# A change to a kernel

A Trainium2 kernel in raw Bass. Each change is traced through the code before it is run; then its result is given, and at the end why.

## The inputs

From the reference program:

~~~python
kernel_name = 'mk_gps_d2_gnn_r16_1bb50b'
~~~

The reference program's inputs, by name, type and shape:

~~~text
x: float32 [3125, 256]
src: int32 [100000]
dst: int32 [100000]
L0_gnn_W: float32 [256, 256]
L0_gnn_att_src: float32 [4, 64]
L0_gnn_att_dst: float32 [4, 64]
L0_gnn_bias: float32 [256]
L0_mix_ln1_g: float32 [256]
L0_mix_ln1_b: float32 [256]
L0_mix_Wx: float32 [256, 256]
L0_mix_bx: float32 [256]
L0_mix_Wq: float32 [32, 4]
L0_mix_Wk: float32 [32, 4]
L0_mix_Wv: float32 [32, 32]
L0_mix_Wo: float32 [256, 256]
L0_mix_bo: float32 [256]
L0_mix_ln2_g: float32 [256]
L0_mix_ln2_b: float32 [256]
L0_mix_W1: float32 [256, 1024]
L0_mix_b1: float32 [1024]
L0_mix_W2: float32 [1024, 256]
L0_mix_b2: float32 [256]
L0_ffn_Wr: float32 [256, 8]
L0_ffn_br: float32 [8]
L0_ffn_ln_g: float32 [8, 256]
L0_ffn_ln_b: float32 [8, 256]
L0_ffn_W1: float32 [8, 256, 1024]
L0_ffn_b1: float32 [8, 1024]
L0_ffn_W2: float32 [8, 1024, 256]
L0_ffn_b2: float32 [8, 256]
L1_gnn_W1: float32 [256, 512]
L1_gnn_a_src1: float32 [4, 128]
L1_gnn_a_dst1: float32 [4, 128]
L1_gnn_b1: float32 [512]
L1_gnn_W2: float32 [512, 512]
L1_gnn_a_src2: float32 [4, 128]
L1_gnn_a_dst2: float32 [4, 128]
L1_gnn_b2: float32 [512]
L1_gnn_W3: float32 [512, 256]
L1_gnn_a_src3: float32 [1, 256]
L1_gnn_a_dst3: float32 [1, 256]
L1_gnn_b3: float32 [256]
L1_gnn_M1: float32 [256, 256]
L1_gnn_mb1: float32 [256]
L1_gnn_M2: float32 [256, 128]
L1_gnn_mb2: float32 [128]
L1_gnn_M3: float32 [128, 256]
L1_gnn_mb3: float32 [256]
L1_mix_w_qkv: float32 [1536, 256]
L1_mix_w_out: float32 [256, 512]
L1_mix_b_out: float32 [256]
L1_ffn_sW1: float32 [256, 256]
L1_ffn_sb1: float32 [256]
L1_ffn_sW2: float32 [256, 128]
L1_ffn_sb2: float32 [128]
L1_ffn_sW3: float32 [128, 256]
L1_ffn_sb3: float32 [256]
L1_ffn_eW1: float32 [4, 256, 128]
L1_ffn_eb1: float32 [4, 128]
L1_ffn_eW2: float32 [4, 128, 64]
L1_ffn_eb2: float32 [4, 64]
L1_ffn_eW3: float32 [4, 64, 256]
L1_ffn_eb3: float32 [4, 256]
L1_ffn_gW: float32 [256, 4]
L1_ffn_gb: float32 [4]
~~~

## The kernel

This version passes the check below. Parts that the changes do not touch are left out, as marked.

~~~python
from contextlib import ExitStack
import concourse.bass as bass
from concourse import mybir
ALU = mybir.AluOpType
ACT = mybir.ActivationFunctionType
AX_X = mybir.AxisListType.X
F32 = mybir.dt.float32
BF16 = mybir.dt.bfloat16
I32 = mybir.dt.int32
ds = bass.ds
N = 3125
R = 125
T = N // R
# ... lines 14 to 71 left out
def stage_edge_codes(nc, m, X, x_rows, x_in, sums):
    HB = EP // 8
    with Stage(nc, "codes") as s:
# ... lines 75 to 88 left out
        hot, counted, summed, prefix = s.sem("hot"), s.sem("counted"), s.sem("summed"), s.sem("prefix")
# ... lines 90 to 92 left out
        def _(sp):
# ... lines 94 to 102 left out
            sp.wait_ge(summed, 3)
# ... lines 104 to 119 left out
        def _(dve):
# ... lines 121 to 123 left out
            nc.vector.tensor_copy(numbers[:], m.iota[0:R, 0:25].unsqueeze(2).to_broadcast([R, 25, 2]))
# ... lines 125 to 134 left out
            counting = numbers[:].unsqueeze(1).to_broadcast([R, HB // 2, 25, 2])
            with dve.Fori(0, 4) as i:
                for par in range(2):
                    dve.wait_ge(spent, i * 2 + par + 1)
                    for oh, x in ((ohu, wub), (ohv, wvb)):
                        code = x[:, ds((i * 2 + par) * HB, HB)].rearrange("p (x y) -> p x y", y=2).unsqueeze(2).to_broadcast([R, HB // 2, 25, 2])
# ... lines 141 to 146 left out
            nc.vector.tensor_reduce(hist[:], psh[0:25, :, 0:25].rearrange("p n b -> p b n"), AX_X, ALU.add).then_inc(summed, 1)
            dve.wait_ge(prefix, 1)
            nc.vector.tensor_reduce(base[:], psh[0:25, 0, 0:25], AX_X, ALU.add)
            nc.vector.tensor_copy(histT[:], psh[0:25, 1, 0:25]).then_inc(summed, 1)
            dve.wait_ge(prefix, 2)
            nc.vector.drain()
            nc.vector.tensor_scalar(lo[:], psh[0:25, 2, 0:25], base[:, 0:1], None, ALU.add).then_inc(summed, 1)
# ... lines 154 to 157 left out
        def _(pe):
# ... lines 159 to 167 left out
            pe.wait_ge(summed, 1)
            nc.tensor.matmul(psh[0:25, 0, 0:25], m.below[0:25, 0:25], hist[:], start=True, stop=True)
            nc.tensor.transpose(psh[0:25, 1, 0:25], hist[:], m.ident[0:25, 0:25]).then_inc(prefix, 1)
            pe.wait_ge(summed, 2)
# ... lines 172 to 175 left out
class Prepared:
    def __init__(self, W1, ROWS, H, F, J):
        flat, self.H, self.F, self.J = W1.rearrange("p a n -> p (a n)"), H, F, J
        HF, SC, W = H * F, 2 * H, 2 * J + D
# ... lines 180 to 183 left out
        self.both, self.wv = [take(flat, 2 * n).rearrange("p (x n) -> p x n", x=2) for n in (2 * J + HF + SC, D)]
        self.bm, self.bt = take(flat, W)[0:R], take(flat, HF)[0:R]
        self.wg = self.both[:, :, 2 * J:]
        at[0] = 0
        self.wx, self.wb, self.plain, self.att, self.prod = [take(ROWS, 2 * n).rearrange("p (x n) -> p x n", x=2) for n in (D, W, W, HF, HF)]
        self.spread = take(ROWS, 4 * R).rearrange("p (x n) -> p x n", x=4)
    def fold(self, nc):
        HF, SC = self.H * self.F, 2 * self.H
# ... lines 192 to 197 left out
def stage_keys(nc, m, a, K, steps, X, sums, pre):
    G, QK, HF = NW // R, 2 * pre.J, pre.H * pre.F
    W = QK + D
    with Stage(nc, "keys") as s:
# ... lines 202 to 213 left out
        loaded, ready, turned, summed, total, copied = [s.sem(x) for x in ("loaded", "ready", "turned", "summed", "total", "copied")]
        block = s.block()
        @block.sync
        def _(sp):
# ... lines 218 to 222 left out
            for x, v in enumerate((a["L0_gnn_att_src"], a["L0_gnn_att_dst"])):
# ... lines 224 to 234 left out
        def _(dve):
# ... lines 236 to 245 left out
            nc.vector.tensor_copy(steps, m.iota[:, 0:R].unsqueeze(2).to_broadcast([P, R, 2]))
            dve.wait_ge(mix_in, 64)
            nc.vector.tensor_copy(pre.spread[:, 0:2, :], gb[:, 2:4].unsqueeze(2).to_broadcast([P, 2, R]))
            nc.vector.tensor_copy(pre.spread[:, 2:4, :], bx[:].unsqueeze(2).to_broadcast([P, 2, R])).then_inc(spread_ready, 1)
# ... lines 250 to 252 left out
            for x in range(2):
                nc.vector.tensor_scalar(pre.both[:, x, 0:QK], psj[:, x, 0:QK], gb[:, x:x + 1], None, ALU.mult)
                nc.vector.tensor_scalar(pre.wv[:, x, :], psj[:, x, QK:W], gb[:, x:x + 1], None, ALU.mult)
            sums.finish(dve)
            dve.wait_ge(bias_full, 1)
            nc.vector.tensor_copy(pre.bm, pss[0:R, 0, 0:W])
# ... lines 259 to 273 left out
            nc.vector.tensor_reduce(cnt[:], inside[:].rearrange(flat), AX_X, ALU.add).then_inc(summed, 1)
# ... lines 275 to 277 left out
        def _(pe):
            pe.wait_ge(mix_in, 64)
            for x in range(2):
                for k in range(2):
                    last = nc.tensor.matmul(psj[:, x, 0:W], pre.wx[:, k, x * P:(x + 1) * P], pre.wb[:, k, :], start=(k == 0), stop=(k == 1))
            last.then_inc(joined, 1)
            pe.wait_ge(spread_ready, 1)
            for k in range(2):
                nc.tensor.matmul(pss[0:R, 0, 0:W], pre.spread[:, 2 + k, :], pre.wb[:, k, :], start=(k == 0), stop=False)
            pe.wait_ge(copied_plain, 1)
            for x in range(2):
                last = nc.tensor.matmul(pss[0:R, 0, 0:W], pre.spread[:, x, :], pre.plain[:, x, :], start=False, stop=(x == 1))
            last.then_inc(bias_full, 1)
            pe.wait_ge(ready, 1)
            for g in range(G):
                for j, x in enumerate((rel, b)):
# ... lines 294 to 296 left out
            pe.wait_ge(summed, 1)
            nc.tensor.matmul(pss[0:1, 0, 0:1], cnt[:], m.ones[0:R, 0:1], start=True, stop=True).then_inc(total, 1)
        @block.scalar
        def _(act):
            act.wait_ge(joined, 1)
            for x in range(2):
                last = nc.scalar.activation(pre.plain[:, x, :], psj[:, x, 0:W], ACT.Copy)
# ... lines 304 to 320 left out
def stage_counts_mix(nc, m, a, K, steps, ct, ct_out, pre, X, XN, mean, rstd, again, AL, HX, W1, W2):
    H, F, J = pre.H, pre.F, pre.J
    HF, SC, QK, HEADS, KR, MH, HALF = H * F, 2 * H, 2 * J, 8, 4, 8, PAIRS - 6
    SCORES, LAST = QK + HF, 2 * T - 1
    with Stage(nc, "merge") as s:
# ... lines 326 to 335 left out
        ps, pst, psh, psy = s.ps("ps", BANKS), s.ps("pst", 1), s.ps("psh", 2), s.ps("psy", 2)
        hot, full, free = s.sem("hot"), s.sem("full"), s.sem("free")
        fold_done, normed, turned, copied, projected = [s.sem(n) for n in ("fold_done", "normed", "turned", "copied", "projected")]
        gat_out, small_out, stepped, multiplied, exped = [s.sem(n) for n in ("gat_out", "small_out", "stepped", "multiplied", "exped")]
# ... lines 340 to 347 left out
        def _(sp):
            for n in range(TWOS):
                t0, t1 = 2 * n, min(2 * n + 2, T)
                sp.wait_ge(free, 7 * t1)
                tile_dma(sp, m.CTQ[:, :, t0 * R:t1 * R], ct[:, n % 2, :, 0:(t1 - t0) * R], ct_out[n % 2])
        @block.gpsimd
        def _(pool):
            nc.gpsimd.memset(qT[:], 1.0).then_inc(ones_set, 1)
            pool.dma_start(wo[:], a["L0_mix_Wo"].rearrange("(c p) n -> p c n", p=P)).then_inc(wo_in, 16)
            pool.dma_start(right[J:J + 1, :], a["L0_mix_bo"].unsqueeze(0)).then_inc(right_in, 16)
# ... lines 358 to 361 left out
            nc.gpsimd.memset(HX[:, :, :, F:F + 1], 1.0)
            pool.wait_ge(multiplied, 4)
# ... lines 364 to 366 left out
        def _(dve):
            def one_hot(n, part):
                t, ((p0, p1), jobs), c, (oh, c0) = n // 2, HALVES_[n % 2], part // 2, ((ohq, 0), (ohb, 2))[part % 2]
                numbers = steps.unsqueeze(1).to_broadcast([P, p1 - p0, R, 2])
                if n > 1 and part == 0:
                    dve.wait_ge(full, (n - 2) // 2 * 7 + (3 if n % 2 == 0 else 7))
                code = K[:, c0 + c, t, 2 * p0:2 * p1].rearrange("p (x y) -> p x y", y=2).unsqueeze(2).to_broadcast([P, p1 - p0, R, 2])
# ... lines 374 to 376 left out
            def projection(t):
                dve.wait_ge(projected, t + 1)
                nc.vector.tensor_tensor(HX[:, t, :, 0:F], psy[0:R, t % 2, QK:SCORES].rearrange("p (h f) -> p h f", h=H),
                                        pre.bt.rearrange("p (h f) -> p h f", h=H), ALU.add).then_inc(gat_out, 1)
            def softmaxes():
                dve.wait_ge(small_out, T)
                nc.vector.tensor_tensor(mix[:], mix[:], pre.bm[:, 0:QK].unsqueeze(1).to_broadcast([R, T, QK]), ALU.add)
# ... lines 384 to 387 left out
                nc.vector.tensor_tensor(q4, q4, red[:].unsqueeze(3).to_broadcast([R, T, HEADS, KR]), ALU.subtract)
                dve.wait_ge(multiplied, 1)
# ... lines 390 to 392 left out
                dve.wait_ge(multiplied, 2)
                nc.vector.tensor_tensor(k, k, pst[0:R, 0, R:R + J].unsqueeze(1).to_broadcast([R, T, J]), ALU.subtract)
# ... lines 395 to 398 left out
                nc.vector.tensor_tensor(k, k, again.unsqueeze(2).to_broadcast([R, T, J]), ALU.mult).then_inc(stepped, 1)
            def values():
                nc.vector.tensor_reduce(red[:], q4, AX_X, ALU.add)
                nc.vector.drain()
                nc.vector.reciprocal(red[:], red[:])
                nc.vector.drain()
                nc.vector.tensor_tensor(q4, q4, red[:].unsqueeze(3).to_broadcast([R, T, HEADS, KR]), ALU.mult)
                dve.wait_ge(multiplied, 3)
                nc.vector.reciprocal(inv[:], psy[0:J, 1, 0:1])
                nc.vector.drain()
                nc.vector.tensor_scalar(kx[:], psy[0:J, 0, 0:D], inv[:, 0:1], None, ALU.mult).then_inc(stepped, 1)
                dve.wait_ge(multiplied, 4)
# ... lines 411 to 413 left out
                dve.wait_ge(multiplied, 6)
# ... lines 415 to 424 left out
            def beat(e):
                if e + 3 < T:
                    hidden_norm(e + 3)
                if e % U == 0 and e < T:
# ... lines 429 to 431 left out
                    nc.vector.tensor_tensor(X[:, g, :], X[:, g, :], b2[:].unsqueeze(1).to_broadcast([R, U, D]), ALU.add)
# ... lines 433 to 463 left out
        def _(pe):
            def count(t, j, windows):
# ... lines 466 to 472 left out
                for x, w in enumerate(windows):
# ... lines 474 to 496 left out
            def softmaxes():
                pe.wait_ge(stepped, 1)
                nc.tensor.transpose(pst[0:J, 0, 0:R], kmax[:], m.ident[0:R, 0:R]).then_inc(multiplied, 1)
                pe.wait_ge(stepped, 2)
                nc.tensor.matmul(pst[0:R, 0, R:R + J], m.ones[0:J, 0:R], diag[:], start=True, stop=True).then_inc(multiplied, 1)
            def key_sums(tiles):
# ... lines 503 to 508 left out
                if tiles[-1] == T - 1:
                    last.then_inc(multiplied, 1)
            def values():
# ... lines 512 to 518 left out
                last.then_inc(multiplied, 1)
# ... lines 520 to 522 left out
                last.then_inc(multiplied, 1)
# ... lines 524 to 527 left out
                last.then_inc(multiplied, 1)
            def turn_queries(g):
                if g > 1:
                    pe.wait_ge(q_moved, g + 1)
                for j, t in enumerate(FOURS[g]):
                    last = nc.tensor.transpose(psh[0:J, g % 2, j * R:(j + 1) * R], q[:, t, :], m.ident[0:R, 0:R])
                last.then_inc(q_turned, 1)
            def mixed(g):
# ... lines 536 to 542 left out
                for j, t in enumerate(FOURS[g]):
# ... lines 544 to 573 left out
            for n in range(2 * T):
                t, jobs = n // 2, HALVES_[n % 2][1]
                for i, (j, windows) in enumerate(jobs):
# ... lines 577 to 600 left out
        def _(act):
# ... lines 602 to 648 left out
            for n in range(2 * T):
                t, jobs = n // 2, HALVES_[n % 2][1]
                for i, (j, windows) in enumerate(jobs):
# ... lines 652 to 666 left out
                if n == SUMMED:
                    act.wait_ge(q_turned, 1)
                    nc.scalar.activation(kxT[:].rearrange("p c j -> p (c j)"), pst[:, 0, 0:2 * J], ACT.Copy).then_inc(q_moved, 1)
                    act.wait_ge(multiplied, 5)
# ... lines 671 to 682 left out
def await_counts(eng, ct_out):
    for n, x in enumerate(ct_out):
        eng.wait_ge(x, 32 * len(range(n, TWOS, 2)))
def stage_counts_general(nc, m, wstart_rows, ct_out):
    BLOCKS = (EDGES + CAP - 1) // CAP
    with Stage(nc, "general") as s:
# ... lines 689 to 696 left out
        ps = s.ps("ps", 7)
# ... lines 698 to 701 left out
        def dve_part(dve):
            nc.vector.memset(tiny[:], TINY)
            dve.wait_ge(starts_in, 16)
            floor_div(nc, offw[:], m.pcol[0:R, 0:1].to_broadcast([R, R]), T * QW)
# ... lines 706 to 717 left out
            with dve.Fori(0, T) as t:
                dve.wait_ge(out, t * 32 + 32)
                nc.vector.memset(nl[:], 0.0).then_inc(zeroed, 1)
                with dve.Fori(0, BLOCKS) as r:
                    dve.wait_ge(loaded, t * (16 * BLOCKS) + r * 16 + 16)
                    nc.vector.tensor_tensor(relq[:], e[:, :, 0].unsqueeze(1).to_broadcast([P, T, 2]),
                                            wstart[:, ds(t * T, T)].unsqueeze(2).to_broadcast([P, T, 2]), ALU.subtract)
                    nc.vector.drain()
                    nc.vector.tensor_tensor(ohb[:], e[:, :, 1].unsqueeze(2).to_broadcast([P, 2, R]), iota.unsqueeze(1).to_broadcast([P, 2, R]), ALU.is_equal)
                    for c in range(2):
                        last = nc.vector.tensor_tensor(ohq[:, :, c], relq[:, :, c].unsqueeze(2).to_broadcast([P, T, QW]),
                                                       iota.unsqueeze(1).to_broadcast([P, T, QW]), ALU.is_equal)
# ... lines 730 to 747 left out
        def pe_part(pe):
            with pe.Fori(0, T) as t:
                with pe.Fori(0, BLOCKS) as r:
                    pe.wait_ge(hot, t * BLOCKS + r + 1)
                    for j, windows in JOBS:
                        for x, w in enumerate(windows):
# ... lines 754 to 782 left out
class Stats:
# ... lines 784 to 790 left out
    def finish(self, dve):
# ... lines 792 to 804 left out
        nc.vector.reciprocal(self.rstd, self.std[:])
        if self.again is not None:
# ... lines 807 to 811 left out
            nc.vector.reciprocal(self.again, self.std[:])
# ... lines 813 to 835 left out
        ps = s.ps("ps", U)
# ... lines 837 to 893 left out
        ps = s.ps("ps", 2 * MC)
# ... lines 895 to 922 left out
class RowProducts:
# ... lines 924 to 928 left out
        self.ps = s.ps("ps", 3 * len(outs))
        self.staged, self.full = s.sem("staged"), s.sem("full")
        self.free = [s.sem(f"free{n}") for n in range(readers)]
    def bank(self, k, o):
        return RING3[k] * len(self.outs) + o
    def psum(self, k, o):
        return self.ps[0:R, self.bank(k, o), 0:self.outs[o][0]]
# ... lines 936 to 947 left out
    def multiply(self, pe):
# ... lines 949 to 952 left out
        with pe.Fori(0, T // U) as i:
            for k in range(U):
# ... lines 955 to 958 left out
                for o, (width, rhs) in enumerate(self.outs):
                    for c, right in enumerate(rhs):
# ... lines 961 to 969 left out
def stage_gat_project(nc, m, g, feed, KC, w, att_s, att_d, bias, AL, HX, kept=None, ahead=None, folds=None):
    H, G, F = g.heads, HX.shape[2], HX.shape[3] - 1
    HF = G * F
    PARTS = max(HF // 256, 1)
    HP, WP = G // PARTS, HF // PARTS
    SC = 2 * H // PARTS
    from_rows = feed.shape[0] == N
    with Stage(nc, g.name + "p") as s:
# ... lines 978 to 984 left out
        ps = s.ps("ps", 3 * PARTS)
        loaded, folded, bias_in = s.sem("loaded"), s.sem("folded"), s.sem("bias_in")
        parts = KC if folds is not None else KC + 2
# ... lines 988 to 998 left out
        def _(sp):
            if folds is None:
                weights(sp)
                for j, x in enumerate((att_s, att_d)):
# ... lines 1003 to 1016 left out
        def _(pool):
            nc.gpsimd.memset(HX[:, :, :, F:F + 1], 1.0)
# ... lines 1019 to 1025 left out
        def _(pe):
# ... lines 1027 to 1045 left out
            if not from_rows:
                pe.wait_ge(loaded, 16 * parts)
# ... lines 1048 to 1051 left out
            else:
                turn(0, 0)
                pe.wait_ge(loaded, 16 * parts)
# ... lines 1055 to 1064 left out
        def _(dve):
            if folds is not None:
                nc.vector.tensor_copy(wt[:, :, :, WP:WP + SC], folds.rearrange("p c (x n) -> p c x n", x=PARTS)).then_inc(folded, 1)
            else:
                dve.wait_ge(loaded, 16 * parts)
# ... lines 1070 to 1080 left out
            with dve.Fori(0, T // U) as i:
                for k in range(U):
                    t = i * U + k
                    wait_apart(dve, s.tick, full, t + 1 + U)
                    nc.vector.tensor_tensor(HX[:, ds(t, 1), :, 0:F].rearrange("p o (x h) f -> p (o x) h f", x=PARTS),
# ... lines 1086 to 1100 left out
GROUPS = [(0, 9, 3, 3), (9, 8, 2, 4), (17, 8, 2, 4)]
NG = len(GROUPS)
TURN = 6
def stage_gat_attend(nc, m, g, AL, HX, OUT, X=None, spare=None):
    H, F, HG = g.heads, g.feat, min(g.heads, 2)
    PASSES, UT, BODY = H // HG, HG * T, HG * TURN
    LOOPED = 4 if HG == 2 else 3
    W = HG * F
    with Stage(nc, g.name + "a") as s:
# ... lines 1110 to 1114 left out
        raw, rec = s.sb("raw", [R, 2, HG, F + 1]), s.sb("rec", [R, 2, HG])
        y = s.sb("y", [R, 2, W])
        if g.out == "elu":
            low = s.sb("low", [R, 2, W])
# ... lines 1119 to 1129 left out
        def spread_bank(h, c):
            banks, per = GROUPS[c][2:]
            side = (h * NG + c) % 2
            return pst[0:R, 3 * side:3 * side + banks, 0:per * R]
# ... lines 1134 to 1188 left out
        def _(dve):
# ... lines 1190 to 1209 left out
            def invert(q, i, k):
                p = (q + k // HG) % 2
                dve.wait_ge(copied, (tile_of(q, i, k) + 1) * HG + 2)
                nc.vector.reciprocal(rec[:, p, :], raw[:, p, :, F]).then_inc(inverted, 1)
# ... lines 1214 to 1235 left out
        def _(act):
# ... lines 1237 to 1245 left out
            def weights(q, i, k, c):
                gi = unit(q, i, k) * NG + c
                a0, n, banks, per = GROUPS[c]
# ... lines 1249 to 1251 left out
                nc.scalar.activation(wt[:, side, 0:n * R].rearrange("p (b n) -> p b n", b=banks),
                                     pst[0:R, 3 * side:3 * side + banks, 0:per * R], ACT.Copy).then_inc(weighted, 1)
            def rows(q, i, k):
# ... lines 1255 to 1258 left out
                nc.scalar.activation(raw[:, (q + k // HG) % 2, k % HG, :], pso[0:R, unit(q, 0, k) % 2, 0:F + 1], ACT.Copy).then_inc(copied, 1)
# ... lines 1260 to 1272 left out
            def step(q, i, k):
# ... lines 1274 to 1284 left out
                if g.out == "elu" and (k - 3) % HG == HG - 1 and not before_all(q, i, k - 3):
                    low_part(q, i, k - 3)
            units(act, step, True)
            if g.out == "elu":
# ... lines 1289 to 1293 left out
        def _(pool):
            nc.gpsimd.tensor_scalar(cd[:], AL[:, H:2 * H, :], 0.8, None, ALU.mult).then_inc(offset_ready, 1)
            def rows(q, i, p, gp):
                t = i * 2 + p
                yt = y[:, gp, :] if g.out != "plain" else cols(OUT[:, ds(t, 1), :])
                pool.wait_ge(inverted, q * T + t + 1)
                if g.out == "elu" and not (q == 0 and isinstance(i, int) and i == 0):
                    wait_apart(pool, s.tick, y_out[gp], (i + (q * T + p) // 2) * 32)
                nc.gpsimd.tensor_tensor(yt.rearrange("p (h f) -> p h f", h=HG), raw[:, gp, :, 0:F],
                                        rec[:, gp, :].unsqueeze(2).to_broadcast([R, HG, F]), ALU.mult).then_inc(rows_free, 1)
                nc.gpsimd.drain()
                if g.out == "elu":
                    nc.gpsimd.tensor_scalar(low[:, gp, :], yt, 0.0, -3e38, ALU.min, ALU.max).then_inc(low_ready, 1)
                    nc.gpsimd.tensor_scalar(yt, yt, 3e38, 0.0, ALU.min, ALU.max)
                    nc.gpsimd.drain()
                    nc.gpsimd.tensor_scalar(yt, yt, -1.0, 1.0, ALU.add, ALU.mult)
                    nc.gpsimd.drain()
                    pool.wait_ge(low_exp, q * T + t + 1)
                    nc.gpsimd.tensor_tensor(yt, yt, low[:, gp, :], ALU.add)
                    nc.gpsimd.drain()
                if g.out == "relu":
                    nc.gpsimd.tensor_scalar(yt, yt, 3e38, 0.0, ALU.min, ALU.max)
                    nc.gpsimd.drain()
                    xt = cols(X[:, ds(t, 1), q * W:(q + 1) * W])
                    nc.gpsimd.tensor_tensor(xt, xt, yt, ALU.add)
                    nc.gpsimd.drain()
                elif g.out == "elu":
                    tile_dma(pool, OUT[ds(t * R, R), q * W:(q + 1) * W], yt, y_out[gp])
# ... lines 1322 to 1329 left out
            if g.out == "elu":
# ... lines 1331 to 1333 left out
        def _(pe):
# ... lines 1335 to 1337 left out
            def turn(q, i, k, c):
                gi = unit(q, i, k) * NG + c
                a0, n, banks, per = GROUPS[c]
# ... lines 1341 to 1343 left out
                for j in range(n):
                    col = (j % per) * R
                    last = nc.tensor.transpose(pst[0:R, 3 * side + j // per, col:col + R], x[:, ring(q, k), (a0 + j) * R:(a0 + j + 1) * R],
                                               m.ident[0:R, 0:R])
                last.then_inc(turned, 1)
            def gather(q, i, k, c):
# ... lines 1350 to 1355 left out
                for j in range(n):
                    a = a0 + j
                    last = nc.tensor.matmul(pso[0:R, unit(q, 0, k) % 2, 0:F + 1], wt[:, side, j * R:(j + 1) * R], HX[:, a, q * HG + k % HG, :],
# ... lines 1359 to 1367 left out
            for h in range(H):
                for c, (a0, n, banks, per) in enumerate(GROUPS):
# ... lines 1370 to 1372 left out
                    bank = spread_bank(h, c)
                    for j in range(n):
                        last = nc.tensor.transpose(bank[:, j // per, (j % per) * R:(j % per + 1) * R], AL[:, h, a0 + j:a0 + j + 1].to_broadcast([R, R]),
# ... lines 1376 to 1384 left out
def stage_gat_sums(nc, m, g, AL, HX, OUT, X=None, spare=None, ct_out=()):
    S, G, F = g.heads, HX.shape[2], HX.shape[3] - 1
    J = 1 if F == P else 2
    NS, NU, GR, XR, CR, YR = G // J * T, G * T, G // J, 2 * J + 1, 3 if spare is None else 4, 4 if g.out == "elu" else 2
    W, per, CH = J * (F + 1), 3, 8
    parts = [(0, R)] if J == 1 else [(0, 64), (64, R)]
    tiles = [range(per * c, per * c + per if c < CH - 1 else T) for c in range(CH)]
    most = 4
    with Stage(nc, g.name + "a") as s:
# ... lines 1394 to 1399 left out
        raw, rec = s.sb("raw", [R, J, T, F + 1]), s.sb("rec", [R, J, T])
        if g.out == "elu":
            y = s.sb("y", [R, YR, most, F])
            low = s.sb("low", [R, 2, most, F])
        ends, least, both = s.sb("ends", [R, 2 * S]), s.sb("least", [R, S]), s.sb("both", [R, 2 * S])
# ... lines 1405 to 1411 left out
        ps = s.ps("ps", 8)
# ... lines 1413 to 1417 left out
        risen, weighed, multiplied, summed, moved, divided = [s.sem(n) for n in ("risen", "weighed", "multiplied", "summed", "moved", "divided")]
# ... lines 1419 to 1427 left out
        def pieces(c):
            found = [(t, (t - tiles[c][0]) * W, k, 0, F + 1) for t in tiles[c] if t < per * CH for k in range(len(parts))]
            if c < 2 and J == 1:
                cut = 512 - per * W
                found.append((T - 1, per * W, 0) + ((0, cut), (cut, W))[c])
            elif c < 2:
                found.append((T - 1, per * W - c * (F + 1), c, 0, F + 1))
            return found
        def sections(n):
            return [(a0, a0 + k) for a0, k, _, _ in GROUPS] if n < 2 else [(0, T)]
        def upto(n, k=0):
            return sum(len(sections(i)) for i in range(n)) + k + 1
        def row_bank(h, c):
            banks, width = GROUPS[c][2:]
            side = (h * NG + c) % 2
            return ps[0:R, 3 * side:3 * side + banks, 0:width * R]
        def row_cols(h, c):
            a0, n, banks, _ = GROUPS[c]
            return grow[:, h, a0 * R:(a0 + n) * R].rearrange("p (b n) -> p b n", b=banks)
        @block.sync
        def _(sp):
            await_counts(sp, ct_out)
            for m_ in range(NS):
                if m_ == CR and S > 1:
                    sp.wait_ge(rows_ready, 1)
                    sp.dma_start(m.RW, turned[:]).then_inc(rows_kept, 16)
                    sp.wait_ge(rows_kept, 16)
                if m_ >= CR:
                    sp.wait_ge(weighed, upto((m_ - CR + 1) * J) - 1)
                h, j = (m_ // T + 1) * J + (m_ % T - CR) // 5, (m_ % T - CR) % 5
                if CR <= m_ % T < CR + 5 * J and h < S:
                    sp.dma_start(grow[25 * j:25 * (j + 1), h, :], m.RW[h * T:(h + 1) * T].rearrange("t r -> (t r)").partition_broadcast(25)).then_inc(rows_in[h], 16)
                sb = m_ % T
                tile_dma(sp, ct[:, m_ % CR, :], m.CT[sb * R:(sb + 1) * R], ct_in[m_ % CR])
        @block.gpsimd
        def _(pool):
            nc.gpsimd.memset(under[:], UNDER).then_inc(stepped, 1)
            if g.out == "elu":
                for n in range(G * CH):
                    gr, c = n // CH, n % CH
                    t0, t1 = tiles[c][0], tiles[c][-1] + 1
                    pool.wait_ge(y_ready, n + 1)
                    tile_dma(pool, OUT[t0 * R:t1 * R, gr * F:(gr + 1) * F].rearrange("(t p) f -> p t f", p=R), y[:, n % YR, 0:t1 - t0, :], y_out[n % YR])
                for k in range(YR):
                    pool.wait_ge(y_out[k], 32 * (G * CH // YR))
        @block.vector
        def _(dve):
            def prepare():
                nc.vector.tensor_reduce(ends[:, 0:S], AL[:, 0:S, :], AX_X, ALU.max)
                nc.vector.tensor_reduce(least[:], AL[:, 0:S, :], AX_X, ALU.min)
                nc.vector.drain()
                nc.vector.tensor_scalar(ends[:, S:2 * S], least[:], -1.0, None, ALU.mult).then_inc(stepped, 1)
                dve.wait_ge(crossed, 1)
                nc.vector.tensor_reduce(end[:], ps[0:2 * S, 0, 0:R], AX_X, ALU.max)
                nc.vector.drain()
                nc.vector.tensor_scalar(diag[:], m.ident[0:2 * S, 0:2 * S], end[:, 0:1], None, ALU.mult).then_inc(stepped, 1)
                dve.wait_ge(crossed, 2)
                nc.vector.tensor_copy(both[:], ps[0:R, 1, 0:2 * S])
                nc.vector.drain()
                nc.vector.tensor_tensor(middle[:], both[:, 0:S], both[:, S:2 * S], ALU.subtract)
                nc.vector.tensor_tensor(wide[:], both[0:1, 0:S], both[0:1, S:2 * S], ALU.add)
                nc.vector.drain()
                nc.vector.tensor_scalar(middle[:], middle[:], 0.5, None, ALU.mult)
                nc.vector.tensor_reduce(wide[:, 0:1], wide[:], AX_X, ALU.max)
                nc.vector.drain()
                nc.vector.tensor_tensor(far[:], AL[:, S:2 * S, :], middle[:].unsqueeze(2).to_broadcast([R, S, T]), ALU.add)
                nc.vector.tensor_tensor(near[:], AL[:, 0:S, :], middle[:].unsqueeze(2).to_broadcast([R, S, T]), ALU.subtract)
                nc.vector.tensor_scalar(wide[:, 0:1], wide[:, 0:1], SPAN, None, ALU.is_gt)
                nc.vector.drain()
                nc.vector.tensor_scalar(far[:], far[:], SPAN / 2, None, ALU.min).then_inc(stepped, 1)
                nc.vector.tensor_scalar(near[:], near[:], SPAN / 2, -SPAN / 2, ALU.min, ALU.max).then_inc(stepped, 1)
                nc.vector.tensor_tensor(m.flag[:], m.flag[:], wide[:, 0:1], ALU.max)
            def weigh(n):
                gr, sb, j = place(n)
                h, step = head(gr, j), n // J
                dve.wait_ge(ct_in[step % CR], 32 * (step // CR + 1))
                for k, (a, b) in enumerate(sections(n)):
                    dve.wait_ge(risen, upto(n, k))
                    part = x[:, n % XR, a * R:b * R]
                    nc.vector.scalar_tensor_tensor(out=part, in0=part, scalar=flat[:, h, sb:sb + 1], in1=ct[:, step % CR, a * R:b * R],
                                                   op0=ALU.add, op1=ALU.mult).then_inc(weighed, 1)
# ... lines 1509 to 1525 stand in the diff
                    nc.vector.tensor_scalar(low[:, n % 2, 0:t1 - t0, :], yt, 0.0, None, ALU.min).then_inc(low_ready, 1)
                else:
                    nc.vector.drain()
                    xt = X[:, t0:t1, cols]
                    nc.vector.scalar_tensor_tensor(out=xt, in0=yt, scalar=0.0, in1=xt, op0=ALU.max, op1=ALU.add).then_inc(divided, 1)
            def elu(gr, c):
                n, t0, t1 = gr * CH + c, tiles[c][0], tiles[c][-1] + 1
                yt = y[:, n % YR, 0:t1 - t0, :]
                dve.wait_ge(low_exp, n + 1)
                nc.vector.scalar_tensor_tensor(out=yt, in0=low[:, n % 2, 0:t1 - t0, :], scalar=-1.0, in1=yt, op0=ALU.add, op1=ALU.max).then_inc(y_ready, 1)
            prepare()
            if S > 1:
                dve.wait_ge(turned_ready, 1)
                nc.vector.tensor_copy(turned[:], ps[0:S * T, 6, 0:R]).then_inc(rows_ready, 1)
            for h in range(1, J):
                for c in range(NG):
                    dve.wait_ge(spread, h * NG + c + 1)
                    nc.vector.tensor_copy(row_cols(h, c), row_bank(h, c)).then_inc(row_dve, 1)
            dve.wait_ge(factors, 1)
            for n in range(NU + XR + CH + 2):
                if n < NU:
                    weigh(n)
                for gr in range(GR):
                    c = n - last(gr) - XR + J
                    if g.out == "elu" and 0 <= c - 2 < CH:
                        elu(gr, c - 2)
                    if 0 <= c < CH:
                        for j in range(J):
                            divide(gr, c, j)
        @block.scalar
        def _(act):
            def rise_part(n, a, b):
                gr, sb, j = place(n)
                h = head(gr, j)
                nc.scalar.activation(x[:, n % XR, a * R:b * R], grow[:, h, a * R:b * R], ACT.Relu, bias=minus[:, h, sb:sb + 1],
                                     scale=steep[:, h, sb:sb + 1]).then_inc(risen, 1)
            def rise(n):
                gr, sb, j = place(n)
                h = head(gr, j)
                if n >= XR:
                    act.wait_ge(multiplied, (n - XR) // J + 1)
                if h >= J and sb == 0:
                    act.wait_ge(rows_in[h], 80)
                elif j > 0 and n == j:
                    act.wait_ge(row_dve, j * NG)
                for a, b in sections(n):
                    rise_part(n, a, b)
            def move(gr, c):
                if gr > 0 and c == 0:
                    act.wait_ge(divided, gr * CH * J)
                if c < CH - 1:
                    act.wait_ge(summed, gr * (CH - 1) + c + 1)
# ... lines 1578 to 1585 stand in the diff
                        done = nc.scalar.activation(raw[a:b, j, t, f0:f1], ps[64 * j:64 * j + b - a, c, col + k * (F + 1):col + k * (F + 1) + f1 - f0], ACT.Copy)
                done.then_inc(moved, 1)
            def lower(gr, c):
                n = gr * CH + c
                act.wait_ge(low_ready, n + 1)
                part = low[:, n % 2, 0:len(tiles[c]), :]
                nc.scalar.activation(part, part, ACT.Exp).then_inc(low_exp, 1)
            act.wait_ge(stepped, 4)
            nc.scalar.activation(far[:], far[:], ACT.Exp, bias=under[:], scale=0.8).then_inc(far_ready, 1)
            act.wait_ge(stepped, 5)
            nc.scalar.activation(flat[:], near[:], ACT.Exp, bias=under[:], scale=0.2)
            nc.scalar.activation(steep[:], near[:], ACT.Exp)
            nc.scalar.drain()
            nc.scalar.activation(minus[:], flat[:], ACT.Copy, scale=-1.0).then_inc(factors, 1)
            for c in range(NG):
                act.wait_ge(spread, c + 1)
                nc.scalar.activation(row_cols(0, c), row_bank(0, c), ACT.Copy).then_inc(row_act, 1)
                nc.scalar.drain()
                rise_part(0, *sections(0)[c])
            for n in range(1, NU + XR + CH):
                if n < NU:
                    rise(n)
# ... lines 1608 to 1614 stand in the diff
                    if g.out == "elu" and (0 if gr < GR - 1 else CH - 2) <= c < CH:
                        lower(gr, c)
        @block.tensor
        def _(pe):
            pe.wait_ge(stepped, 2)
            nc.tensor.transpose(ps[0:2 * S, 0, 0:R], ends[:], m.ident[0:R, 0:R]).then_inc(crossed, 1)
            pe.wait_ge(stepped, 3)
            nc.tensor.matmul(ps[0:R, 1, 0:2 * S], m.ones[0:2 * S, 0:R], diag[:], start=True, stop=True).then_inc(crossed, 1)
            pe.wait_ge(far_ready, 1)
            if S > 1:
                nc.tensor.transpose(ps[0:S * T, 6, 0:R], far[:].rearrange("p s t -> p (s t)"), m.ident[0:R, 0:R]).then_inc(turned_ready, 1)
            for h in range(J):
                for c, (a0, n, banks, width) in enumerate(GROUPS):
                    k = h * NG + c - 2
                    if k >= NG:
                        pe.wait_ge(row_dve, k - NG + 1)
                    elif k >= 0:
                        pe.wait_ge(row_act, k + 1)
                    bank = row_bank(h, c)
                    for j in range(n):
                        done = nc.tensor.transpose(bank[:, j // width, (j % width) * R:(j % width + 1) * R], far[:, h, a0 + j:a0 + j + 1].to_broadcast([R, R]),
                                                   m.ident[0:R, 0:R])
                    done.then_inc(spread, 1)
            pe.wait_ge(row_act, NG)
            if J > 1:
                pe.wait_ge(row_dve, (J - 1) * NG)
            if S > 1:
                pe.wait_ge(rows_ready, 1)
            def product(step, i, j, c, t, col, k, f0, f1):
                gr, sb = step // T, step % T
                a, b = parts[k]
                col += k * (F + 1)
                return nc.tensor.matmul(ps[64 * j:64 * j + b - a, c, col:col + f1 - f0], x[:, (step * J + j) % XR, t * R + a:t * R + b],
                                        HX[:, sb, gr * J + j, f0:f1], start=(sb == 0 and i == 0), stop=(sb == T - 1), skip_group_check=True)
            for step in range(2 // J):
                for q in range(NG):
                    a0, a1 = sections(0)[q]
                    pe.wait_ge(weighed, upto(step * J + J - 1, q))
                    for c in range(CH):
                        for i, piece in enumerate(pieces(c)):
                            if a0 * R < piece[0] * R + R <= a1 * R:
                                for j in range(J):
                                    done = product(step, i, j, c, *piece)
                done.then_inc(multiplied, 1)
            for step in range(2 // J, NS - 2):
                gr, sb = step // T, step % T
                pe.wait_ge(weighed, upto(step * J + J - 1))
                for c in range(CH):
                    if sb == 0 and gr > 0:
                        pe.wait_ge(moved, (gr - 1) * CH + c + 1)
                    for i, piece in enumerate(pieces(c)):
                        for j in range(J):
                            done = product(step, i, j, c, *piece)
                    if c == CH - 1:
                        done.then_inc(multiplied, 1)
                    elif sb == T - 1:
                        done.then_inc(summed, 1)
            for c in range(CH):
                for step in (NS - 2, NS - 1):
                    if c == 0:
                        pe.wait_ge(weighed, upto(step * J + J - 1))
                    for i, piece in enumerate(pieces(c)):
                        for j in range(J):
                            done = product(step, i, j, c, *piece)
                if c == CH - 1:
                    done.then_inc(multiplied, 2)
                else:
                    done.then_inc(summed, 1)
def stage_dense(nc, m, a, ROWS, X, back, mean, rstd):
    with Stage(nc, "dense") as s:
        s.sems.append(back)
        w1, w2, w3 = s.sb("w1", [P, 2, 2 * P]), s.sb("w2", [P, 2, P]), s.sb("w3", [P, D])
        b1, b2 = s.sb("b1", [P, 2]), s.sb("b2", [P, 1])
        xT, r1, r2 = s.sb("xT", [P, 2, 2, 4 * R]), s.sb("r1", [P, 2, 2, 4 * R]), s.sb("r2", [P, 2, 4 * R])
        pst, psh, psy = s.ps("pst", 2), s.ps("psh", 3), s.ps("psy", 3)
        loaded, turned, left_in, right_in = s.sem("loaded"), s.sem("turned"), s.sem("left_in"), s.sem("right_in")
        first, first_out, second, second_out, third, added = [s.sem(n) for n in ("first", "first_out", "second", "second_out", "third", "added")]
        sums = Stats(nc, s, mean, rstd)
        NGR = len(FOURS)
        block = s.block()
# ... lines 1695 to 1704 left out
        def _(pe):
            def turn(g):
# ... lines 1707 to 1709 left out
                for c in range(2):
                    for x, t in enumerate(FOURS[g]):
# ... lines 1712 to 1729 left out
            def layer3(g):
                pe.wait_ge(second_out, g + 1)
                for x, t in enumerate(FOURS[g]):
# ... lines 1733 to 1787 left out
def stage_add_row(nc, name, vectors, X, more=None):
    with Stage(nc, name) as s:
# ... lines 1790 to 1793 left out
        def _(sp):
            for j, v in enumerate(vectors):
                sp.dma_start(vt[:, j, :], v.partition_broadcast(R)).then_inc(loaded, 16)
        @block.vector
        def _(dve):
# ... lines 1799 to 1802 left out
            for j in range(len(vectors)):
                nc.vector.tensor_tensor(X, X, vt[:, j, :].unsqueeze(1).to_broadcast([R, T, D]), ALU.add)
                nc.vector.drain()
class SmallProduct:
    def __init__(self, nc, s, m, q, K, rows, X, banks=None):
# ... lines 1808 to 1812 left out
        self.moved, self.full, self.free = s.sem("q_moved"), s.sem("sum_full"), s.sem("sum_free")
# ... lines 1814 to 1818 left out
    def multiply(self, pe):
        nc, K = self.nc, self.K
        def turn(g):
            if g > 1:
                pe.wait_ge(self.moved, g - 1)
            for j, t in enumerate(FOURS[g]):
                last = nc.tensor.transpose(self.pst[0:K, g % 2, j * R:(j + 1) * R], self.q[:, t, :], self.m.ident[0:R, 0:R])
            last.then_inc(self.turned, 1)
        def multiply(g):
            pe.wait_ge(self.moved, g + 1)
            for j, t in enumerate(FOURS[g]):
# ... lines 1830 to 1839 left out
    def move(self, act):
        act.wait_ge(self.ones_set, 1)
        for g, tiles in enumerate(FOURS):
            act.wait_ge(self.turned, g + 1)
            if g > 2:
                act.wait_ge(self.full, FOURS[g - 3][-1] + 1)
            n = len(tiles) * R
            self.nc.scalar.activation(self.qT[0:self.K, g % 3, 0:n], self.pst[0:self.K, g % 2, 0:n], ACT.Copy).then_inc(self.moved, 1)
# ... lines 1848 to 1851 left out
def stage_norm_logits(nc, m, name, rows, mean, rstd, outT, w, b, E, PR, kept=None):
    RINGS = 4
    with Stage(nc, name) as s:
        wt, bt = s.sb("w", [P, 2, E]), s.sb("b", [R, E])
        xn = s.sb("xn", [R, RINGS, D]) if kept is None else None
        ps, psl = s.ps("ps", RINGS), s.ps("psl", 1)
# ... lines 1858 to 1866 left out
        def _(dve):
# ... lines 1868 to 1873 left out
            nc.vector.tensor_tensor(PR, psl[0:R, 0, 0:T * E].rearrange("p (t e) -> p t e", t=T), bt[:].unsqueeze(1).to_broadcast([R, T, E]), ALU.add)
# ... lines 1875 to 1901 left out
class GateMath:
# ... lines 1903 to 1906 left out
    def spread(self, x):
        return x.unsqueeze(2).to_broadcast([R, T, self.E])
# ... lines 1909 to 1911 left out
    def compute(self, dve):
        nc, PR, E, GATE, PICK = self.nc, self.PR, self.E, self.GATE, self.PICK
        wide = [R, T, E]
        drain = nc.vector.drain
        def divide(x):
# ... lines 1917 to 1919 left out
            nc.vector.reciprocal(self.red[:], self.red[:])
# ... lines 1921 to 1930 left out
        for e in range(E):
            pe_ = PR[:, :, e:e + 1].to_broadcast(wide)
# ... lines 1933 to 1936 left out
            if e < E - 1:
                after = [R, T, E - 1 - e]
                nc.vector.tensor_tensor(self.cmp[:, :, e + 1:], PR[:, :, e:e + 1].to_broadcast(after), PR[:, :, e + 1:], ALU.is_equal)
# ... lines 1940 to 1978 left out
def stage_route(nc, m, XN, AGAIN, GATE, PICK, TOKEN, PLACE, WGT, EID):
    E = 8
    with Stage(nc, "route") as s:
# ... lines 1982 to 1988 left out
        ps, psi = s.ps("ps", 2), s.ps("psi", 1)
# ... lines 1990 to 2015 left out
        def _(dve):
# ... lines 2017 to 2047 left out
            nc.vector.tensor_tensor(pos[:], pos[:], base[:].to_broadcast(wide), ALU.add)
# ... lines 2049 to 2056 left out
            for j, x in enumerate((low, high)):
                nc.vector.tensor_tensor(same[:], x[:], best[:, j:j + 1, :].to_broadcast(wide), ALU.is_equal)
# ... lines 2059 to 2069 left out
            for c in range(2):
                tile, value = intile[:, c, :, 0, :], m.place1[0:R].rearrange("p (c t) -> p c t", c=2)[:, c, :]
                tiles, lanes = [R, T, NT], [R, T, ET]
                nc.vector.tensor_tensor(tile, lane[:, c, :].unsqueeze(2).to_broadcast(tiles), m.iota[0:R, 0:NT].unsqueeze(1).to_broadcast(tiles), ALU.is_equal)
                nc.vector.tensor_tensor(inlane[:, c], best[:, c, :].unsqueeze(2).to_broadcast(lanes), m.iota[0:R, 0:ET].unsqueeze(1).to_broadcast(lanes), ALU.is_equal)
                drain()
                nc.vector.tensor_tensor(intile[:, c, :, 1, :], tile, gate[:, c, :].unsqueeze(2).to_broadcast(tiles), ALU.mult)
                drain()
                nc.vector.tensor_tensor(tile, tile, value.unsqueeze(2).to_broadcast(tiles), ALU.mult).then_inc(placed, 1)
# ... lines 2079 to 2100 left out
def stage_routed(nc, m, EID, TOKEN, PLACE, WGT, small, w1, WB, w_in, loads, GATE, b2, X, mean, rstd, layers):
# ... lines 2102 to 2104 left out
    with Stage(nc, "moe") as s:
# ... lines 2106 to 2116 left out
        for n, (w, att_s, att_d, fold_to) in enumerate(layers):
# ... lines 2118 to 2129 left out
        def _(sp):
# ... lines 2131 to 2141 left out
            for j in range(NT):
# ... lines 2143 to 2145 left out
                if j in FOLD_LOADS:
                    wt, att, arrived, w, att_s, att_d, _ = folding[FOLD_LOADS.index(j)]
                    sp.dma_start(wt, w.rearrange("(c p) n -> p c n", p=P)).then_inc(arrived, 16)
                    for x, v in enumerate((att_s, att_d)):
# ... lines 2150 to 2156 left out
            for k, g in enumerate(groups):
# ... lines 2158 to 2226 left out
        def _(dve):
# ... lines 2228 to 2256 left out
            for k, g in enumerate(groups):
# ... lines 2258 to 2267 left out
        def _(act):
# ... lines 2269 to 2275 left out
            sm_rows.move(act)
            sums.root(act)
def stage_linear_attention(nc, m, a, xT, WEFF, vectors, X):
# ... lines 2279 to 2281 left out
    with ExitStack() as cc:
        DOTS = cc.enter_context(nc.sbuf_tensor("lin_DOTS" + Names.tag, [P, PAIRS, P], F32))[:]
        with Stage(nc, "lina") as s:
# ... lines 2285 to 2287 left out
            both, eps = s.sb("both", [R, 2, HEADS]), s.sb("eps", [R, 1])
            ps, psd = s.ps("ps", 6), s.ps("psd", 1)
# ... lines 2290 to 2294 left out
            def _(sp):
                for c in range(2):
                    sp.dma_start(wkv[:, c], a["w_kvT"][c * P:(c + 1) * P]).then_inc(loaded, 16)
                for j, v in enumerate(vectors):
# ... lines 2299 to 2325 left out
            def _(dve):
# ... lines 2327 to 2333 left out
                nc.vector.tensor_tensor(blocks, blocks, wm[:].unsqueeze(2).to_broadcast([P, 4 * HEADS, DH]), ALU.subtract).then_inc(centred, 1)
# ... lines 2335 to 2337 left out
                def scale(t):
# ... lines 2339 to 2341 left out
                    nc.vector.reciprocal(both[:, t % 2, :], both[:, t % 2, :])
# ... lines 2343 to 2345 left out
                    nc.vector.tensor_tensor(kv[:, t % 3, 0].rearrange("p (h f) -> p h f", f=DH), ps[0:R, 2 * (t % 3), 0:IN].rearrange("p (h f) -> p h f", f=DH),
                                            both[:, t % 2, :].unsqueeze(2).to_broadcast([R, HEADS, DH]), ALU.mult).then_inc(k_ready, 1)
# ... lines 2348 to 2378 left out
        with Stage(nc, "linb") as s:
            wq, wo = s.sb("wq", [P, PAIRS, D]), s.sb("wo", [P, PAIRS, D])
            mo = s.sb("mo", [P, PAIRS, D])
            ps, psw = s.ps("ps", PAIRS), s.ps("psw", 2)
            loaded, full, moved, done = s.sem("loaded"), s.sem("full"), s.sem("moved"), s.sem("done")
# ... lines 2384 to 2389 left out
            def _(pe):
# ... lines 2391 to 2393 left out
                pe.wait_ge(moved, PAIRS)
# ... lines 2395 to 2397 left out
                last.then_inc(done, 1)
            @block.scalar
            def _(act):
                for x in range(PAIRS):
                    act.wait_ge(full, x + 1)
                    nc.scalar.activation(mo[:, x, :], ps[:, x, 0:D], ACT.Copy).then_inc(moved, 1)
                act.wait_ge(done, 1)
                nc.scalar.activation(WEFF, psw[:, :, 0:D], ACT.Copy)
def stage_rows_add(nc, m, name, parts, X, KEEP=None, kept=None):
    with Stage(nc, name) as s:
        loaded = s.sem("loaded")
        rhs, loads = [], []
        for j, (xT, c, w) in enumerate(parts):
# ... lines 2411 to 2415 left out
        rp = RowProducts(nc, s, [(xT, c) for xT, c, _ in parts], [(D, rhs)], 1, lambda pe: pe.wait_ge(loaded, 16 * len(loads)))
# ... lines 2417 to 2439 left out
def stage_last_ffn(nc, m, a, xT, PR, X, OUT, GB):
    E, PAIRS_ = 4, 2
    with Stage(nc, "ffn") as s:
# ... lines 2443 to 2474 left out
        def _(sp):
# ... lines 2476 to 2480 left out
            late = [(w2[:], a["L1_ffn_sW2"].rearrange("(c p) n -> p c n", p=P)), (b2[:], a["c_sb2"]), (c2[:], a["c_eb2"]),
                    (w3[:], a["L1_ffn_sW3"]), (e3[:], a["L1_ffn_eW3"].rearrange("(x o) p n -> (o p) x n", o=2)),
                    (b3[0:E, :], a["L1_ffn_eb3"]), (b3[E:E + 1, :], a["L1_ffn_sb3"].unsqueeze(0))]
# ... lines 2484 to 2488 left out
            for n, (moved, n0, n1) in enumerate(((2, 0, EARLY), (len(FOURS), EARLY, N))):
                sp.wait_ge(gate_moved, moved)
# ... lines 2491 to 2507 left out
        def _(pe):
            def layer(j, n):
# ... lines 2510 to 2514 left out
                for c, lhs in enumerate(left):
# ... lines 2516 to 2533 left out
            def turn(g):
                if g > 0:
                    pe.wait_ge(gate_moved, g)
                for x, t in enumerate(FOURS[g]):
# ... lines 2538 to 2609 left out
def build(nc, a, out):
# ... lines 2611 to 2625 left out
    with ExitStack() as ctx:
# ... lines 2627 to 2642 left out
        def networks(general):
# ... lines 2644 to 2652 left out
            with ExitStack() as cx:
# ... lines 2654 to 2693 left out
                g1, g2, g3 = Gat("g1", 4, P, "elu", 4), Gat("g2", 4, P, "elu", 4), Gat("g3", 1, D, "plain", 2)
# ... lines 2695 to 2773 left out
~~~

## The check

Each version is built for the chip and then run in the instruction-level simulator with its race detector on. The run must end, and the outputs must be finite and agree with the reference within bounds. A version can fail by a data race, a semaphore race, a deadlock, NaN or inf, wrong values, a read of memory that it has not written, or a refusal by the build. The simulator fills memory that was never written with NaN and refuses most reads of bytes that still belong to an earlier tile.

## Change 1, to the kernel above

~~~diff
--- before.py
+++ after.py
@@ -1509,17 +1509,34 @@
             def divide(gr, c, j):
                 n, t0, t1 = (gr * CH + c) * J + j, tiles[c][0], tiles[c][-1] + 1
                 cols = slice((gr * J + j) * F, (gr * J + j + 1) * F)
-                dve.wait_ge(moved, gr * CH + c + 1)
-                nc.vector.reciprocal(rec[:, j, t0:t1], raw[:, j, t0:t1, F])
-                nc.vector.drain()
-                over = rec[:, j, t0:t1].unsqueeze(2).to_broadcast([R, t1 - t0, F])
+                straight = g.out == "elu" and gr == GR - 1
+                if not straight:
+                    dve.wait_ge(moved, gr * CH + c + 1)
+                    nc.vector.reciprocal(rec[:, j, t0:t1], raw[:, j, t0:t1, F])
+                    nc.vector.drain()
+                    over = rec[:, j, t0:t1].unsqueeze(2).to_broadcast([R, t1 - t0, F])
+                else:
+                    if c < CH - 1:
+                        dve.wait_ge(summed, gr * (CH - 1) + c + 1)
+                    else:
+                        dve.wait_ge(multiplied, NS)
+                        dve.wait_ge(moved, gr * CH + 2)
+                        nc.vector.reciprocal(rec[:, j, T - 1:T], raw[:, j, T - 1:T, F])
+                    bank = ps[0:R, c, 0:per * W].rearrange("p (t w) -> p t w", t=per)
+                    nc.vector.reciprocal(rec[:, j, t0:t0 + per], bank[:, :, F])
+                    nc.vector.drain()
                 if g.out == "plain":
                     nc.vector.tensor_tensor(OUT[:, t0:t1, cols], raw[:, j, t0:t1, 0:F], over, ALU.mult).then_inc(divided, 1)
                     return
                 yt = y[:, n % YR, 0:t1 - t0, :] if g.out == "elu" else raw[:, j, t0:t1, 0:F]
                 if g.out == "elu" and n >= YR:
                     dve.wait_ge(y_out[n % YR], 32 * (n // YR))
-                done = nc.vector.tensor_tensor(yt, raw[:, j, t0:t1, 0:F], over, ALU.mult)
+                if straight:
+                    if c == CH - 1:
+                        nc.vector.tensor_scalar(yt[:, per, :], raw[:, j, T - 1, 0:F], rec[:, j, T - 1:T], None, ALU.mult)
+                    done = nc.vector.tensor_tensor(yt[:, 0:per, :], bank[:, :, 0:F], rec[:, j, t0:t0 + per].unsqueeze(2).to_broadcast([R, per, F]), ALU.mult)
+                else:
+                    done = nc.vector.tensor_tensor(yt, raw[:, j, t0:t1, 0:F], over, ALU.mult)
                 if g.out == "elu":
                     done.then_inc(divided, 1)
                     nc.vector.drain()
@@ -1578,8 +1595,9 @@
                 else:
                     act.wait_ge(multiplied, (gr + 1) * T)
                 t0, n = tiles[c][0], per
+                rest = g.out == "elu" and gr == GR - 1
                 for j in range(J):
-                    for k, (a, b) in enumerate(parts):
+                    for k, (a, b) in enumerate(() if rest else parts):
                         done = nc.scalar.activation(raw[a:b, j, t0:t0 + n, :], ps[64 * j:64 * j + b - a, c, 0:n * W].rearrange("p (t w) -> p t w", t=n)[:, :, k * (F + 1):(k + 1) * (F + 1)], ACT.Copy)
                     for t, col, k, f0, f1 in pieces(c)[n * len(parts):]:
                         a, b = parts[k]
@@ -1608,7 +1626,8 @@
                 for gr in range(GR):
                     if n == last(gr) + XR - J:
                         for c in range(CH):
-                            move(gr, c)
+                            if not (g.out == "elu" and gr == GR - 1 and c > 1):
+                                move(gr, c)
                             if g.out == "elu" and gr == GR - 1 and c > 1:
                                 lower(gr, c - 2)
                     c = n - last(gr) - XR
~~~

### Trace

1. The diff in order, without judgement.
 - `divide`: new flag `straight = g.out == "elu" and gr == GR - 1`. The old branch keeps `moved`, `rec` and `raw`. The new branch waits on `summed` or `multiplied`/`moved`, and reads `ps` bank c directly into `rec`.
 - `divide`, product: `yt[:, 0:per, :]` comes from the bank. For c == CH-1, `yt[:, per, :]` comes from `raw[:, j, T - 1, 0:F]`.
 - `move`: with `rest`, the bulk copies of the last group vanish and the tail pieces stay.
 - Scalar loop: `move(GR-1, c)` runs only for c = 0 and 1.

2. Constants for g1 and g2: heads 4, F = 128, so J = 1, G = GR = 4, T = 25, NS = NU = 100, XR = 3, W = 129, per = 3, CH = 8. `parts` is one piece, (0, 125). `tiles[7]` is 21..24 and every other entry has three tiles. `cut` = 512 - 387 = 125. The tail of tile 24 is columns 387:512 of bank 0 (f 0..124) and columns 387:391 of bank 1 (f 125..128). g3 is "plain", so both flags are false and its path is unchanged.

3. Does `summed` carry the right count? In groups 0..2 the PE gives 7 increments each at sb = 24, which makes 21. The final loop adds one per c = 0..6 after both steps 98 and 99. `gr * (CH - 1) + c + 1` is 22 for c = 0, 25 for c = 3 and 28 for c = 6. Each is reached by the step-99 matmul of that same bank. The Trainium skill (TensorE) says matmuls complete in program order, so the last one's increment covers the bank. The count closes.

4. Bank 7: `multiplied` receives 1 for each of steps 0..97, which is 98, and then 2, giving 100 = NS. The increment is on the final matmul of bank 7. `pieces(7)` holds tiles 21, 22 and 23 only, which matches the three-tile `bank` view.

5. Who writes the tile 24 row? `move(3,0)` has `for k, (a, b) in enumerate(())`, so only `pieces(0)[3:]` runs: raw[.., 24, 0:125] from bank 0 columns 387:512. `move(3,1)` writes 125:129 from bank 1 columns 387:391. `done` is bound each time by the tail copy. `moved` stands at 3 * 8 = 24 after groups 0..2, so these two make 26. `dve.wait_ge(moved, gr * CH + 2)` is 26 and covers both halves, including the denominator at f = 128. PE's own waits on `moved` peak at 2 * 8 + 8 = 24, so dropping six increments starves nobody there.

6. Could the tail copies overwrite raw tile 24 while group 2 still reads it? `move(3,0)` keeps `act.wait_ge(divided, 24)`. Divides 0..23 each increment once, and divide(2,7) is number 24. The overwrite is ordered.

7. Shapes. `ps[0:R, c, 0:387]` becomes [125, 3, 129]; column 128 gives [125, 3], matching `rec[:, j, t0:t0 + 3]`. `bank[:, :, 0:F]` is [125, 3, 128], as are the broadcast and `yt[:, 0:3, :]`. For c = 7, t0 = 21, `yt[:, 3, :]` and raw tile 24 are [125, 128], with a [125, 1] scalar. The product has one PSUM input and one SBUF input, both fp32, which the Trainium skill (PSUM) allows for VectorE. The columns match those the old `move` copied.

8. Same-engine hazards. Both reciprocals for c = 7 precede `nc.vector.drain()`, and the products follow it. `yt` is written by two instructions; `done.then_inc(divided, 1)` is followed by another drain before `low` reads `yt`. The `yt` slot is still guarded by `y_out[n % YR]`, placed before either write. For n = 31 that is slot 3 at 32 * 7, the completion of output 27. Nothing is left open here.

9. Is there a cycle? Scalar now does move 0, move 1, lower 0, ..., lower 5 in one iteration, then lowers 6 and 7 later. Lower(c) needs divide(c), which needs `summed` from PE. For c ≥ 2, elu(c-2) precedes divide(c) and needs lower(c-2). Divide(7) needs elu(5), hence lower 5, and `moved` 26, which Scalar gave before lower 0. `last(gr)` is not printed, but the scheduling expressions using it are unchanged. Divide(3,0) also needs the last `weighed`; the old `moved` wait depended on that same final product. No cycle appears.

10. Is a PSUM bank accessed by two engines together? After `summed` = 22, VectorE reads bank 0 columns 0..386 while ScalarE may read columns 387..511. Nothing orders these two reads, and bank 1 is alike at `summed` = 23. The Trainium skill (PSUM) says ACT and DVE reads on one bank × quadrant collide on silicon, even at disjoint columns. So this is a real hardware exposure. The check is the simulator's race detector, and the question is whether read against read counts there. No written byte is involved and the values cannot differ by order. In `stage_keys` of the passing kernel, ScalarE copies `psj[:, x, 0:W]` after `joined` while VectorE also reads `psj[:, x, 0:QK]`. The VectorE wait there is left out, so this only hints that such pairs are tolerated. The point stays a risk.

11. Does PE write a bank under a direct read? After bank c's last product PE moves to c + 1 and never returns, since group 3 is the last. The tail matmuls of banks 0 and 1 belong to `pieces(0)` and `pieces(1)` and precede their `summed` increments. No write meets a read inside the stage. The stage exit code is left out.

12. Weighing. Values, counts, shapes and slots all close. The riskiest new access is the direct bank read by VectorE: the `summed` wait orders it against PE, while against ScalarE's tail copy in banks 0 and 1 it is unordered but read-only on both sides. The forecast is a pass, with a bank conflict report as the chief alternative.

Verdict before the run: it passes the check (chance of passing: 76 in 100).

### Result

The version failed with a data race.

~~~text
PsumBankConflict: PSUM bank conflict (core 0): Activation READ(g1a_ps) and the earlier DVE READ(g1a_ps) both use PSUM bank 0, partitions 0-31, and nothing orders them: the earlier instruction is DVE instruction #1594 and engine Activation is only synchronized with DVE instructions through #1593.
Prior Instruction I-23876 : DVE Reciprocal wait:S[g1a_summed]>=22 out=[dt.float32@g1a_rec_set:[[25, 125], [1, 3]]] in=[dt.float32@g1a_ps_set+128:[[4096, 125], [129, 3]]] 
Current Instruction I-24278 : ACT Activation wait:S[g1a_summed]>=22 out=[dt.float32@g1a_raw_set+3096:[[3225, 125], [1, 125]]] in=[dt.float32@g1a_ps_set+387:[[4096, 125], [1, 125]], 0, 1, 0] func=ActivationFunctionType.Copy  update:S[g1a_moved]++1
~~~

## Trying a fix

Step 10 found it: `divide(3, 0)` and the tail copy of `move(3, 0)` both wait only for `g1a_summed` >= 22, then read bank 0; bank 1 repeats this at 23. Waiting for `moved` 25 and 26 puts the direct reads after the tail copies.

~~~diff
--- before.py
+++ after.py
@@ -1519,4 +1519,6 @@
                     if c < CH - 1:
                         dve.wait_ge(summed, gr * (CH - 1) + c + 1)
+                        if c < 2:
+                            dve.wait_ge(moved, gr * CH + c + 1)
                     else:
                         dve.wait_ge(multiplied, NS)
~~~

`move(3, 0)` and `move(3, 1)` raise `moved` to 25 and 26 on their only reads of banks 0 and 1, so both VectorE reads of each bank follow them. ScalarE needs only `divided` 24 and `summed` 22 and 23 there, none of which waits for `divide(3, 0)`, so no cycle arises. Banks 2 to 7 have no ScalarE read in the last group. The left-out stage exit, now behind VectorE's last bank reads, is the remaining risk. Chance of passing: 90 in 100.

The patched version passed the check.

The run confirms the patch under the check; the patched version was not run on a chip. The patch cures the fault. It gives up the overlap of VectorE's reads of banks 0 and 1 with ScalarE's tail copies, and keeps the direct reads of all eight banks. The cause's "both wait only for `g1a_summed` >= 22" is false: ScalarE also waits for `divided` 24. The wait for `moved` 26 at c = 7 is now redundant.

## Why change 1 failed

The rule that decides the case, in the message and in the Trainium skill (PSUM), is that two engines on one bank × quadrant collide, reads against reads and disjoint columns included. A shared wait on `summed` orders each reader after the PE, not after the other reader's read of the bank, and `act.wait_ge(divided, gr * CH * J)` covers only the divides of earlier groups. Before the change, `divide` read only `raw` after `moved`, so ScalarE alone read the last group's sums from these banks. On a chip, accesses that overlap in time would raise `PSUM_COLLISION` and mostly return wrong data.

The trace in hindsight. Step 10 found the exact pair, bank and semaphore values and cited the right rule, then noted that "No written byte is involved" and asked whether read against read counts in the check. The result settles that: it does. The rule is about simultaneous access, so unchanged bytes do not help, and "the values cannot differ by order" leaves out that colliding readers get wrong data.

The comfort taken from `stage_keys` was unsound. The printed `dve.wait_ge(bias_full, 1)` comes after VectorE's `psj` reads, so it does not order them. Whether those reads come after ScalarE's copy depends on omitted lines, so nothing was shown to be tolerated. Step 12 repeated the error of step 10 when it weighed the pair as "unordered but read-only on both sides".

Step 5 counted `moved` rightly, and the patched version uses those same two increments, 25 and 26, to order the reads.

To carry over. When a change lets a second engine read a PSUM bank directly, list every other engine's remaining access to that bank and quadrant and require that semaphore waits, directly or through a chain, order the two, even for two reads of disjoint columns. A shared wait on the producer orders neither reader against the other.
